# A change to a kernel

A Trainium2 kernel in raw Bass. Each change is traced through the code before it is run; then its result is given, and at the end why.

## The inputs

The reference program's inputs, by name, type and shape:

~~~text
L0_attn_x: float32 [8, 512, 128]
L0_attn_w_qkv: float32 [384, 128]
L0_attn_b_qkv: float32 [384]
L0_attn_w_out: float32 [128, 128]
L0_attn_b_out: float32 [128]
L0_ffn_w_gate: float32 [352, 128]
L0_ffn_w_up: float32 [352, 128]
L0_ffn_w_down: float32 [128, 352]
L1_attn_slope_rate: float32 [8, 1, 1]
L1_attn_qkvu_w: float32 [512, 128]
L1_attn_qkvu_b: float32 [512]
L1_attn_out_w: float32 [128, 128]
L1_attn_out_b: float32 [128]
L1_attn_theta: float32 [8, 1, 16]
L1_ffn_w_gate: float32 [352, 128]
L1_ffn_w_up: float32 [352, 128]
L1_ffn_w_down: float32 [128, 352]
L2_attn_Wq: float32 [128, 128]
L2_attn_Wk: float32 [128, 128]
L2_attn_Wv: float32 [128, 128]
L2_attn_Wo: float32 [128, 128]
L2_attn_pek: float32 [257, 8]
L2_attn_pev: float32 [257, 8]
L2_ffn_wqkv: float32 [2, 128, 1536]
L2_ffn_q_scale: float32 [2, 64]
L2_ffn_k_scale: float32 [2, 64]
L2_ffn_wo: float32 [2, 512, 128]
L2_ffn_ln_g: float32 [2, 128]
L2_ffn_ln_b: float32 [2, 128]
L2_ffn_w1: float32 [2, 128, 682]
L2_ffn_b1: float32 [2, 682]
L2_ffn_w2: float32 [2, 341, 128]
L2_ffn_b2: float32 [2, 128]
L3_attn_wq: float32 [128, 128]
L3_attn_bq: float32 [128]
L3_attn_wu: float32 [128, 128]
L3_attn_bu: float32 [128]
L3_ffn_router_w: float32 [8, 128]
L3_ffn_w1: float32 [8, 128, 512]
L3_ffn_w2: float32 [8, 512, 128]
~~~

## The kernel

This version passes the check below. Parts that the changes do not touch are left out, as marked.

~~~python
from contextlib import ExitStack
import numpy as np
import concourse.bass as bass
from concourse import mybir
F32 = mybir.dt.float32
BF16 = mybir.dt.bfloat16
I32 = mybir.dt.int32
U32 = mybir.dt.uint32
ALU = mybir.AluOpType
ACT = mybir.ActivationFunctionType
AX = mybir.AxisListType
P = 128
B, S, D = 8, 512, 128
NT = B * S // P
TB = S // P
H = 16
HD = D // H
SPLITS = 3
KR = 6 * HD
NEG = -1e30
LQ = 64
# ... lines 22 to 24 left out
ds = bass.ds
class Scope:
    def __init__(self, nc, stage):
        self.nc, self.stage, self.stack, self.sems = nc, stage, ExitStack(), []
# ... lines 29 to 36 left out
    def sb(self, name, shape, dt=F32):
        return self.stack.enter_context(self.nc.sbuf_tensor(f"{self.stage}_{name}", shape, dt))
    def ps(self, name, shape, dt=F32):
        return self.stack.enter_context(self.nc.psum_tensor(f"{self.stage}_{name}", shape, dt))
    def sem(self, name):
        self.sems.append(self.nc.alloc_semaphore(name=f"{self.stage}_{name}"))
        return self.sems[-1]
    def block(self):
        return self.stack.enter_context(self.nc.Block())
def host_constants():
# ... lines 47 to 50 left out
    c["causal"] = np.where(k <= q, 0.0, NEG).astype(np.float32)
    pos = np.arange(S)
    hi, lo = (pos // 16) * 16.0, (pos % 16) * 1.0
    one = np.ones(S)
    c["alibi_q"] = np.stack([one, one, -hi, -lo]).astype(np.float32)
    c["alibi_k"] = np.stack([hi, lo, one, one]).astype(np.float32)
    r = q % LQ
    near = (k >= r) & (k <= r + LQ)
    c["band"] = np.stack([np.where(near & ok, 0.0, NEG) for ok in (True, (q >= LQ) | (k >= LQ))], 1).astype(np.float32)
    kk = np.arange(2 * P)[None, :] - P
    c["tril_incl"] = (q <= k).astype(np.float32)
    c["ones"] = np.ones((P, P), np.float32)
    c["tok_idx"] = np.broadcast_to(np.arange(S, dtype=np.float32), (P, S)).copy()
# ... lines 64 to 70 stand in the diff
    part = np.arange(P) % 64
    first = np.isin(part // HD, (0, 3, 5))
    c["sel"] = (first[:, None] & (np.arange(P)[:, None] // 64 * HD + part[:, None] % HD == np.arange(2 * HD)[None, :])).astype(np.float32)
    sel = np.zeros((SPLITS * HD, HD), np.float32)
    for s in range(SPLITS):
        sel[s * HD:(s + 1) * HD] = np.eye(HD)
    c["part_sum"] = sel
    c["expert_idx"] = np.broadcast_to(np.arange(8, dtype=np.float32) - 8, (P, 8)).copy()
    f = np.float32
    half = np.arange(0, 64, 2, dtype=f)
    inv = (f(1.0) / (f(10000.0) ** (half / f(64)))).astype(f)
# ... lines 82 to 95 left out
def load_all(nc, pairs, stage):
    with Scope(nc, stage) as s:
# ... lines 98 to 100 left out
        def _(sp):
            for dst, src in pairs:
                sp.dma_start(dst, src).then_inc(loaded, 16)
            sp.wait_ge(loaded, 16 * len(pairs))
def layernorm_stage(nc, stage, X, XN, XNT, ident):
    with Scope(nc, stage) as s:
# ... lines 107 to 151 left out
        def _(act):
            act.wait_ge(var_ready, 1)
            act.activation(rstd[:], var[:], ACT.Sqrt).then_inc(sd_ready, 1)
            act.sem_inc(xt_copied, 1)
            with act.Fori(0, B // 2) as i:
                for u in range(2):
                    b = 2 * i + u
                    act.wait_ge(xt_ready, 2 + b)
                    act.activation(XNT[:, ds(b * S, S)], pt[:, u, :], ACT.Copy).then_inc(xt_copied, 1)
        @block.gpsimd
        def _(pool):
            pool.sem_inc(xn_copied, 1)
            with pool.Fori(0, B // 2) as i:
                for u in range(2):
                    b = 2 * i + u
                    pool.wait_ge(xn_ready, b + 1)
                    pool.tensor_copy(XN[:, ds(4 * b, TB), :], ring[:, u, :, :]).then_inc(xn_copied, 1)
        @block.tensor
        def _(pe):
            pe.sem_inc(xt_ready, 1)
# ... lines 172 to 190 left out
def transpose_weights(nc, stage, ident, jobs):
    n = len(jobs)
    with Scope(nc, stage) as s:
# ... lines 194 to 196 left out
        turned, copied = s.sem("turned"), s.sem("copied")
        block = s.block()
        @block.sync
        def _(sp):
            for i, (src, dst) in enumerate(jobs):
                if i >= 2:
                    sp.wait_ge(turned, i - 1)
                a, b = src.shape
                sp.dma_start(ring[0:a, i % 2, 0:b], src).then_inc(loaded[i % 2], 16)
        @block.tensor
        def _(pe):
            for i, (src, dst) in enumerate(jobs):
                a, b = src.shape
                pe.wait_ge(loaded[i % 2], 16 * (i // 2 + 1))
                if i >= 2:
                    pe.wait_ge(copied, i - 1)
                pe.transpose(pt[0:b, i % 2, 0:a], ring[0:a, i % 2, 0:b], ident[0:a, 0:a]).then_inc(turned, 1)
        @block.scalar
        def _(act):
            for i, (src, dst) in enumerate(jobs):
# ... lines 217 to 334 stand in the diff
                        load_band(hd - 1, h - 1, qd)
# ... lines 336 to 408 stand in the diff
            def relative(b, u, h, hd):
# ... lines 410 to 585 stand in the diff
                    act.dma_start(out_d[ds(bb, 1), 4 * uu + h].rearrange("a r f -> (a r) f"),
                                  OS[32 * h:32 * h + HD + 1, sl, :]).then_inc(o_stored[sl], 16)
            def copy_rel(hd, h, qd):
                act.wait_ge(rel_ready, hd + 1)
                if not (isinstance(hd, int) and hd < 4):
                    act.wait_ge(rel_stored[h], 16 * (qd + 1))
# ... lines 592 to 605 stand in the diff
        SUM = s.sb("SUM", [P, 2, S])
        y_ps = s.ps("y_ps", [P, 2, TB * P])
        o_loaded = [s.sem("o_loaded0"), s.sem("o_loaded1")]
        normed, y_ready, added = s.sem("normed"), s.sem("y_ready"), s.sem("added")
        block = s.block()
        NLD = 2 * H if full else 2
        if full:
            def src(b, p, sums):
                return bass.AP(out_d.tensor, b * H * 9 * S + (HD * S if sums else 0) + p * 32,
                               [[0 if sums else S, HD], [9 * S, H], [1, 32]])
        else:
            def src(b, p, sums):
                return bass.AP(out_d.tensor, b * H * 9 * S + (HD * S if sums else 0), [[9 * S, H], [0 if sums else S, HD], [1, S]])
        @block.sync
        def _(sp):
            with sp.Fori(0, B // 2) as i:
                for u in range(2):
                    b = 2 * i + u
                    sp.wait_ge(y_ready, 1 + 2 * i) if u == 0 else None
                    for sums, t in ((False, O), (True, SUM)):
                        if full:
                            for p in range(H):
                                sp.dma_start(t[p * HD:(p + 1) * HD, u, :].rearrange("d (g t) -> d g t", g=H),
                                             src(b, p, sums)).then_inc(o_loaded[u], 16)
                        else:
                            sp.dma_start(t[:, u, :], src(b, 0, sums)).then_inc(o_loaded[u], 16)
        @block.vector
        def _(dve):
            dve.sem_inc(added, 1)
# ... lines 635 to 639 left out
            with dve.Fori(0, B // 2) as i:
                for u in range(2):
                    norm(2 * i + u, u, i)
                for u in range(2):
                    b = 2 * i + u
                    dve.wait_ge(y_ready, 2 + b)
                    dve.tensor_tensor(X[:, ds(4 * b, TB), :].rearrange("p a f -> p (a f)"), y_ps[:, u, :],
                                      X[:, ds(4 * b, TB), :].rearrange("p a f -> p (a f)"), ALU.add).then_inc(added, 1)
        @block.tensor
        def _(pe):
            pe.sem_inc(y_ready, 1)
# ... lines 651 to 660 left out
MROWS = 2
KR6 = 6 * HD
QROWS = ((0, 0), (8, 1), (16, 2), (24, 0), (32, 1), (40, 0))
KROWS = ((0, 0), (8, 0), (16, 0), (24, 1), (32, 1), (40, 2))
def split_projection(nc, stage, XNT, jobs, values=None):
    NJ = len(jobs)
    N = NJ * B
    with Scope(nc, stage) as s:
        FULL, REST = s.sb("FULL", [P, 2, S]), s.sb("REST", [P, 2, S])
        PARTS = s.sb("PARTS", [P, 4, SPLITS, S], BF16)
        h_ps, v_ps = s.ps("h_ps", [P, 4, S]), s.ps("v_ps", [P, 2, S])
        h_ready, h_read, rest_made, split = s.sem("h_ready"), s.sem("h_read"), s.sem("rest_made"), s.sem("split")
        v_ready, v_copied = s.sem("v_ready"), s.sem("v_copied")
# ... lines 674 to 695 left out
        def _(act):
            for b in range(B):
                for n, (_, bias, scale, _) in enumerate(jobs):
# ... lines 699 to 702 left out
                    bias = 0.0 if bias is None else bias
# ... lines 704 to 743 left out
def turned_attention(nc, stage, X, qd3, kd3, od, rd, w, bias, ident_bf, full, scale=1.0, vall=None, fixed=None,
                     mask=None, sel=None):
    KA = KR6 + (4 if fixed is not None else 0)
    KX = KA + MROWS
    with Scope(nc, stage) as s:
        QS, KS = s.sb("QS", [P, 2, 8 * S], BF16), s.sb("KS", [P, 2, 8 * S], BF16)
        PTS = s.sb("PTS", [P, 2, 4, TB, S])
        VR = s.sb("VR", [P, 2, 4, TB, 32])
        OS = s.sb("OS", [P, 2, S])
        O, RB = s.sb("O", [P, 2, S]), s.sb("RB", [P, 2, S])
        SC, BIAS = s.sb("SC", [P, 2, S // HD]), s.sb("BIAS", [P, 1, D])
# ... lines 755 to 757 left out
        st_ps, s_ps, o_ps = s.ps("st_ps", [P, 3, S]), s.ps("s_ps", [P, 2, 2, S]), s.ps("o_ps", [P, S])
# ... lines 759 to 761 left out
        fixed_loaded, init_done = s.sem("fixed_loaded"), s.sem("init_done")
        scores_ready, max_ready, hilo = s.sem("scores_ready"), s.sem("max_ready"), s.sem("hilo")
        mt_ready, mt_copied = s.sem("mt_ready"), s.sem("mt_copied")
        mt_loaded = [s.sem("mt_loaded0"), s.sem("mt_loaded1")]
        st_ready, probs_ready, pv_done, o_copied = s.sem("st_ready"), s.sem("probs_ready"), s.sem("pv_done"), s.sem("o_copied")
        v_ready, vr_ready = s.sem("v_ready"), s.sem("vr_ready")
# ... lines 768 to 771 left out
        bias_loaded, biased = s.sem("bias_loaded"), s.sem("biased")
# ... lines 773 to 807 left out
        def width(j):
            return S if full else (j + 1) * P
        @block.sync
        def _(sp):
            def load(b, t, d, sem):
                for par in range(2):
                    dst = t[64 * par:64 * par + KR6, b % 2, :]
                    if full:
                        of = d[b].rearrange("r (c t) -> r c t", c=16)[:, :, 256 * par:256 * par + 256]
                        sp.dma_start(dst.rearrange("r (c t) -> r c t", c=16), of).then_inc(sem, 16)
                    else:
                        of = d[b].rearrange("r (g a t) -> r g a t", a=2, t=S)[:, :, par, :]
                        sp.dma_start(dst.rearrange("r (g t) -> r g t", t=S), of).then_inc(sem, 16)
# ... lines 821 to 1090 left out
    return bass.AP(ap.tensor, ap.offset, [list(d) for d in ap.ap] + [[0, n]])
# ... lines 1092 to 1099 left out
    dve.tensor_reduce(sc, blocks(x), AX.X, ALU.max, apply_absolute_value=True)
# ... lines 1101 to 1125 left out
        loaded, rounded, turned, copied = s.sem("loaded"), s.sem("rounded"), s.sem("turned"), s.sem("copied")
# ... lines 1127 to 1257 left out
        last = eng.tensor_tensor(y, y, t, ALU.mult)
# ... lines 1259 to 1262 left out
def linear_attention(nc, stage, X, XNT, c, slope, theta, bias, out_bias, WT, WO, ident):
    with Scope(nc, stage) as s:
# ... lines 1265 to 1270 left out
        kk, ang = s.sb("kk", [P, 2, S]), s.sb("ang", [P, 2, S])
# ... lines 1272 to 1276 left out
        KT = s.sb("KT", [P, 2, TB, P])
# ... lines 1278 to 1281 left out
        ps = s.ps("ps", [P, 8, S])
# ... lines 1283 to 1287 left out
        where = {}
# ... lines 1289 to 1572 left out
        loaded, less_far, turned, split, stored, stacked = (
            s.sem(n) for n in ("loaded", "less_far", "turned", "split", "stored", "stacked"))
# ... lines 1575 to 1620 left out
        m, v1, v2, idx, gs, pos = (s.sb(n, [P, NT]) for n in ("m", "v1", "v2", "idx", "gs", "pos"))
# ... lines 1622 to 1760 left out
LOCH = 8
# ... lines 1762 to 1771 left out
def local_network(nc, stage, X, XNT, YT, ident, c, w):
    with Scope(nc, stage) as s:
# ... lines 1774 to 1783 left out
        QT, KT = s.sb("QT", [P, 4, S]), s.sb("KT", [P, 4, LQ + S])
        MX, SM = s.sb("MX", [P, 2, LOCH]), s.sb("SM", [P, 2, LOCH])
        PB, PT = s.sb("PB", [P, 2, LOCH, P]), s.sb("PT", [P, 2, LOCH, P])
        OT, Y2 = s.sb("OT", [P, 4, S]), s.sb("Y2", [P, S])
        H2, VE, H2N = s.sb("H2", [P, S]), s.sb("VE", [P, S]), s.sb("H2N", [P, S])
        VAR, RS, TN, DIAG = s.sb("VAR", [P, TB]), s.sb("RS", [P, TB]), s.sb("TN", [P, TB]), s.sb("DIAG", [P, TB, P])
        GE, FH = s.sb("GE", [P, 3, S]), s.sb("FH", [P, 3, S])
        ps = s.ps("ps", [P, 8, S])
# ... lines 1792 to 1809 left out
        where = {}
# ... lines 1811 to 2140 left out
        def _(act):
# ... lines 2142 to 2144 left out
            for t in range(END):
# ... lines 2146 to 2170 left out
                for j in range(TB):
# ... lines 2172 to 2178 left out
                    for i in range(2):
                        v = at(t, SCALE + 2 + 4 * j + i)
                        if v is not None:
# ... lines 2182 to 2185 left out
                            dst = KT[:, :, LQ + j * P:LQ + (j + 1) * P] if i else QT[:, :, j * P:(j + 1) * P]
# ... lines 2187 to 2230 left out
def causal_attention(nc, X, XNT, ident, cst, scratch, i):
    with Scope(nc, "a0") as s:
        W, bias, rows = s.sb("W", [P, 4, P]), s.sb("bias", [P, 2]), s.sb("rows", [1, 2, P])
        vall = s.sb("vall", [P, NT, TB, 32])
        mask, alibi = s.sb("mask", [P, 2, 2, P]), s.sb("alibi", [4, 2, S])
        ident_bf, mask_bf, alibi_bf = s.sb("ident_bf", [P, P], BF16), s.sb("mask_bf", [P, 2, 2, P], BF16), s.sb("alibi_bf", [4, 2, S], BF16)
# ... lines 2237 to 2254 left out
        qd, kd, od, rd = scratch
# ... lines 2256 to 2268 left out
def relative_attention(nc, X, XN, XNT, ident, cst, scratch, i):
    with Scope(nc, "a2") as s:
        W, far_key, rows = s.sb("W", [P, 4, P]), s.sb("far_key", [P, 1]), s.sb("rows", [1, 2, P])
        vall = XN[:].rearrange("p n (j f) -> p n j f", j=TB)
        skew_base = s.sb("skew_base", [P, 2 * P])
        rel_k, rel_v = s.sb("rel_k", [KR, P], BF16), s.sb("rel_v", [P, 32])
        skew_d = nc.dram_tensor("skew_d", (4, TB, 2 * P * P), F32).ap()
        band_d = nc.dram_tensor("band_d", (4, TB, 2 * P * P), F32).ap()
        pek, pev = i["pek"], i["pev"]
        load_all(nc, [(skew_base[:], cst["skew_base"]), (rows[0:1, 0, :], bass.AP(pev.tensor, pev.offset, [[0, 1], [0, H], [1, HD]]))]
                 + [(far_key[h * HD:(h + 1) * HD, :], pek[0:1, :].rearrange("a (p b) -> (a p) b", b=1)) for h in range(H)], "a2_load")
        with Scope(nc, "a2_ones") as cs:
            block = cs.block()
            @block.vector
            def _(dve):
                dve.memset(rows[0:1, 1, :], 1.0)
                dve.drain()
# ... lines 2286 to 2295 stand in the diff
        TAB = s.sb("TAB", [P, 2, 2, 2, TB, 64])
        ident_bf, band_bf = s.sb("ident_bf", [P, P], BF16), s.sb("band_bf", [P, 2, 4 * P], BF16)
        with Scope(nc, "f2_casts") as cs:
            band, SC = cs.sb("band", [P, 2, P]), cs.sb("SC", [P, 2, 2, 2, 64])
            loads = [(band[:], cst["band"])]
            for n in range(2):
                for k, (name, tables) in enumerate((("q_scale", ("rot_qc", "rot_qs")), ("k_scale", ("rot_kc", "rot_ks")))):
                    v = i[name][n]
                    loads += [(TAB[:, n, k, a], cst[t]) for a, t in enumerate(tables)]
                    loads += [(SC[:, n, k, 0, :], bass.AP(v.tensor, v.offset, [[0, P], [1, 64]])),
                              (SC[:, n, k, 1, 0:32], bass.AP(v.tensor, v.offset + 32, [[0, P], [1, 32]])),
                              (SC[:, n, k, 1, 32:64], bass.AP(v.tensor, v.offset, [[0, P], [1, 32]]))]
# ... lines 2308 to 2310 left out
            def _(dve):
# ... lines 2312 to 2314 left out
                for k, factor in enumerate((8.0, 1.0)):
                    for n in range(2):
                        for a in range(2):
                            scale = bass.AP(SC[:].tensor, SC[:, n, k, a, :].offset, [list(SC[:].ap[0]), [0, TB], [1, 64]])
# ... lines 2319 to 2322 left out
def reshaped_attention(nc, X, XNT, ident, cst, scratch, i):
    with Scope(nc, "a3") as s:
        W, bias = s.sb("W", [P, 2, P]), s.sb("bias", [P, 1])
        sel, sel_bf, ident_bf = s.sb("sel", [P, 2 * HD]), s.sb("sel_bf", [P, 2 * HD], BF16), s.sb("ident_bf", [P, P], BF16)
# ... lines 2327 to 2335 left out
        qd, kd, od, rd = scratch
        split_projection(nc, "a3_proj", XNT, [(W[:, 0, :], bias[:, 0:1], 1.0, ((qd, QROWS), (kd, KROWS)))])
        turned_attention(nc, "a3_soft", X, qd, kd, od, rd, W[:, 1, :], i["bu"], ident_bf, True,
                         scale=float(1 / np.sqrt(D)), sel=sel_bf[:])
# ... lines 2340 to 2350 left out
def network(nc, i, cst, out):
    with Scope(nc, "net") as s:
        X, XN, XNT = s.sb("X", [P, NT, P]), s.sb("XN", [P, NT, P]), s.sb("XNT", [P, B * S])
        ident = s.sb("ident", [P, P])
        turned = (nc.dram_tensor("query_rows_d", (B, KR6, H * S), BF16).ap(),
                  nc.dram_tensor("key_rows_d", (B, KR6, H * S), BF16).ap(),
                  nc.dram_tensor("heads_d", (B, H, HD + 1, S), F32).ap(), nc.dram_tensor("inverse_sums_d", (B, H, S), F32).ap())
# ... lines 2358 to 2399 left out
~~~

## The check

Each version is built for the chip and then run in the instruction-level simulator with its race detector on. The run must end, and the outputs must be finite and agree with the reference within bounds. A version can fail by a data race, a semaphore race, a deadlock, NaN or inf, wrong values, a read of memory that it has not written, or a refusal by the build. The simulator fills memory that was never written with NaN and refuses most reads of bytes that still belong to an earlier tile.

## Change 1, to the kernel above

~~~diff
--- before.py
+++ after.py
@@ -64,7 +64,7 @@
     c["head_blocks"] = ((np.arange(P)[:, None] // 32) == (np.arange(64)[None, :] // 16)).astype(np.float32)
     ahead = (np.arange(P) // 16 % 2 == 0).astype(np.float32)
     c["quarter"] = np.stack([ahead * np.float32(0.25), ahead * np.float32(np.pi / 2)], 1)
-    c["skew_base"] = np.where(kk <= q, 0.0, NEG).astype(np.float32)
+    c["skew_base"] = np.where(kk <= q, 0.0, -NEG).astype(np.float32)
     half = 2 * (np.arange(P) % 64)[:, None, None] + np.arange(2)[None, :, None]
     c["mask_k"] = (np.arange(P)[None, None, :] > half).astype(np.float32)
     c["mask_q"] = np.where(np.arange(P)[None, None, :] <= half, NEG, 0.0).astype(np.float32)
@@ -217,118 +217,115 @@
                 a, b = src.shape
                 act.wait_ge(turned, i + 1)
                 act.activation(dst, pt[0:b, i % 2, 0:a], ACT.Copy).then_inc(copied, 1)
-def softmax_heads(nc, stage, ident, qd3, kd3, out_d, mode, masks=None, extra=None, vall=None, skew=None):
-    full = mode == "full"
-    KX = KR + (4 if extra is not None else 0)
+BIAS_WINDOWS = BAND_WINDOWS = [(0, P // 2, 1, 3 * P // 2 - 1), (P // 2, P // 2, P // 2 + 1, 3 * P // 2 - 1)]
+def relative_heads(nc, stage, ident, qd3, kd3, out_d, vall, skew_d, band_d, rel_k, rel_v, skew_base):
+    NPR = 8
+    NPT = 5
+    NDMA = 2
     def width(j):
-        return S if full else (j + 1) * P
+        return (j + 1) * P
+    def missing(seq, slots):
+        return sum(m < seq and m % 2 in slots for m in (0, 1, 2, 7))
+    def before(hd, pos):
+        if isinstance(hd, int):
+            return 5 * hd + pos - missing(5 * hd + pos, (0, 1))
+        return 5 * hd + pos - 4
+    def through(qd, h, pos):
+        if isinstance(qd, int):
+            seq = 20 * qd + 5 * h + pos
+            return seq // 2 - missing(seq, ((5 * h + pos) % 2,))
+        return 10 * qd + (5 * h + pos) // 2 - 2
     with Scope(nc, stage) as s:
-        QS = s.sb("QS", [KX, 2, 4 * S], BF16)
-        KS = s.sb("KS", [KX, 2, 4 * S], BF16)
-        OFF = P if skew is not None else 0
-        NPR = 8 if skew is not None else 4
+        QS = s.sb("QS", [KR, 2, 4 * S], BF16)
+        KS = s.sb("KS", [KR, 2, 4 * S], BF16)
+        OFF = P
         PR = s.sb("PR", [P, NPR, OFF + S])
-        NPT = 5 if skew is not None else 4
         PTS = s.sb("PTS", [P, 2, 4, NPT, S])
         VR = s.sb("VR", [P, 2, 4, TB, 32])
         OS = s.sb("OS", [P, 2, S])
-        nmax = s.sb("nmax", [P, 16])
+        least, far_least = s.sb("least", [P, 16]), s.sb("far_least", [P, 16])
+        BIAS = s.sb("BIAS", [P, 4, TB, 2 * P])
+        RS = s.sb("RS", [P, 4, TB, P])
+        PB = s.sb("PB", [P, 2, TB, P])
         s_ps = s.ps("s_ps", [P, 4, S])
         pt_ps = s.ps("pt_ps", [P, 2, S])
         o_ps = s.ps("o_ps", [P, S])
-        v_ps = s.ps("v_ps", [P, S])
+        r_ps = s.ps("r_ps", [P, S])
         opnd_loaded = [s.sem("opnd_loaded0"), s.sem("opnd_loaded1")]
-        extra_loaded = s.sem("extra_loaded")
         init_done = s.sem("init_done")
-        scores_ready, max_ready, probs_ready = s.sem("scores_ready"), s.sem("max_ready"), s.sem("probs_ready")
-        pt_ready, pt_by_dve, pt_by_act = s.sem("pt_ready"), s.sem("pt_by_dve"), s.sem("pt_by_act")
-        v_read, v_ready, vr_ready = s.sem("v_read"), s.sem("v_ready"), s.sem("vr_ready")
-        pv_done, o_copied = s.sem("pv_done"), s.sem("o_copied")
+        scores_ready, least_ready, probs_ready = s.sem("scores_ready"), s.sem("least_ready"), s.sem("probs_ready")
+        pt_ready = s.sem("pt_ready")
+        pt_copied = [s.sem("pt_by_dve"), s.sem("pt_by_act")]
+        vr_ready, pv_done, o_copied = s.sem("vr_ready"), s.sem("pv_done"), s.sem("o_copied")
         o_stored = [s.sem("o_stored0"), s.sem("o_stored1")]
-        if skew is not None:
-            BIAS = s.sb("BIAS", [P, 4, TB, 2 * P])
-            RS = s.sb("RS", [P, 4, TB, P])
-            PB = s.sb("PB", [P, 2, TB, P])
-            r_ps = v_ps
-            rel_ready, rel_copied = s.sem("rel_ready"), s.sem("rel_copied")
-            rel_stored = [s.sem(f"rel_stored{h}") for h in range(4)]
-            bias_loaded = [s.sem(f"bias_loaded{h}") for h in range(4)]
-            band_stored = [s.sem(f"band_stored{h}") for h in range(4)]
-            band_loaded = [s.sem("band_loaded0"), s.sem("band_loaded1")]
-            band_turned, band_copied, parts_max = s.sem("band_turned"), s.sem("band_copied"), s.sem("parts_max")
-            sp_passed, dve_passed = s.sem("sp_passed"), s.sem("dve_passed")
-            far_max = s.sb("far_max", [P, 16])
-            skew_d, band_d = skew["skew_d"], skew["band_d"]
+        rel_ready, rel_copied = s.sem("rel_ready"), s.sem("rel_copied")
+        rel_stored = [s.sem(f"rel_stored{h}") for h in range(4)]
+        bias_loaded = [s.sem(f"bias_loaded{h}") for h in range(4)]
+        band_stored = [s.sem(f"band_stored{h}") for h in range(4)]
+        band_loaded = [s.sem("band_loaded0"), s.sem("band_loaded1")]
+        sp_passed, dve_passed = s.sem("sp_passed"), s.sem("dve_passed")
         block = s.block()
-        def batches(eng, quad, last):
+        def batches(quad, last, eng):
             for u in range(4):
                 quad(0, u, u > 0)
-            with eng.Fori(1, B - 1 if skew is not None else B) as b:
+            with eng.Fori(1, B - 1) as b:
                 for u in range(4):
                     quad(b, u, True)
-            if skew is not None:
-                for u in range(4):
-                    quad(B - 1, u, True)
+            for u in range(4):
+                quad(B - 1, u, True)
             last()
+        def loads_of(b, u):
+            return 16 * NDMA * (2 * b + u // 2 + 1)
+        def window(dram, h, r0, n, c0, m):
+            return bass.AP(dram.tensor, h * TB * 2 * P * P + r0 * 2 * P + c0, [[2 * P, n], [2 * P * P, TB], [1, m]])
+        def diagonal(dram, h):
+            return bass.AP(dram.tensor, h * TB * 2 * P * P + 1, [[2 * P + 1, P], [2 * P * P, TB], [1, P]])
         @block.sync
         def _(sp):
-            def load(b, u, prev):
+            def load(b, u):
                 qd = 4 * b + u
                 sl = u % 2
                 if not (isinstance(b, int) and qd < 2):
                     sp.wait_ge(scores_ready, 16 * (qd - 1))
                 for t, src in ((QS, qd3), (KS, kd3)):
-                    sp.dma_start(t[0:KR, sl, :], src[ds(b, 1), :, u * 4 * S:(u + 1) * 4 * S].rearrange("a p f -> (a p) f")).then_inc(opnd_loaded[sl], 16)
-            if extra is not None:
-                for sl in range(2):
-                    for h in range(4):
-                        sp.dma_start(QS[KR:KX, sl, h * S:(h + 1) * S], extra[0]).then_inc(extra_loaded, 16)
-                        sp.dma_start(KS[KR:KX, sl, h * S:(h + 1) * S], extra[1]).then_inc(extra_loaded, 16)
-            if skew is None:
-                batches(sp, load, lambda: None)
-                return
-            def store_rel(hd, h):
+                    sp.dma_start(t[:, sl, :], src[ds(b, 1), :, u * 4 * S:(u + 1) * 4 * S].rearrange("a p f -> (a p) f")).then_inc(opnd_loaded[sl], 16)
+            def store_rel(hd, h, visit):
                 sp.wait_ge(rel_copied, hd + 1)
                 if not (isinstance(hd, int) and hd < 4):
-                    sp.wait_ge(bias_loaded[h], 16 * (visits(hd) - 1))
-                sp.dma_start(bass.AP(skew_d.tensor, h * TB * 2 * P * P + 1, [[2 * P + 1, P], [2 * P * P, TB], [1, P]]),
-                             RS[:, h, :, :]).then_inc(rel_stored[h], 16)
-            def load_bias(hd, h):
-                sp.wait_ge(rel_stored[h], 16 * visits(hd))
+                    sp.wait_ge(bias_loaded[h], 16 * len(BIAS_WINDOWS) * visit)
+                sp.dma_start(diagonal(skew_d, h), RS[:, h, :, :]).then_inc(rel_stored[h], 16)
+            def load_bias(hd, h, visit):
+                sp.wait_ge(rel_stored[h], 16 * (visit + 1))
                 sp.sem_inc(sp_passed, 1)
                 if not (isinstance(hd, int) and hd < 4):
-                    sp.wait_ge(max_ready, 4 * (hd - 3))
-                sp.dma_start(BIAS[:, h, :, :], bass.AP(skew_d.tensor, h * TB * 2 * P * P, [[2 * P, P], [2 * P * P, TB], [1, 2 * P]])
-                             ).then_inc(bias_loaded[h], 16)
+                    sp.wait_ge(least_ready, 4 * (hd - 3))
+                for r0, n, c0, m in BIAS_WINDOWS:
+                    sp.dma_start(BIAS[r0:r0 + n, h, :, c0:c0 + m], window(skew_d, h, r0, n, c0, m)).then_inc(bias_loaded[h], 16)
             def store_band(hd, h, visit):
                 sp.wait_ge(probs_ready, 4 * (hd + 1))
                 if not (isinstance(hd, int) and hd < 4):
                     sp.wait_ge(band_loaded[h % 2], 16 * (2 * (visit - 1) + h // 2 + 1))
-                pr0 = PR[:, 4 * (h % 2), 0:2 * P]
-                sp.dma_start(bass.AP(band_d.tensor, h * TB * 2 * P * P, [[2 * P, P], [2 * P * P, TB], [1, 2 * P]]),
-                               bass.AP(pr0.tensor, pr0.offset, [list(pr0.ap[0]), [OFF + S + P, TB], [1, 2 * P]])
-                               ).then_inc(band_stored[h], 16)
+                for r0, n, c0, m in BAND_WINDOWS:
+                    pr = PR[r0:r0 + n, 4 * (h % 2), c0:c0 + m]
+                    sp.dma_start(window(band_d, h, r0, n, c0, m),
+                                 bass.AP(pr.tensor, pr.offset, [list(pr.ap[0]), [OFF + S + P, TB], [1, m]])).then_inc(band_stored[h], 16)
             def load_band(hd, h, visit):
-                sp.wait_ge(band_stored[h], 16 * (visit + 1))
+                sp.wait_ge(band_stored[h], 16 * len(BAND_WINDOWS) * (visit + 1))
                 sp.sem_inc(sp_passed, 1)
                 if not (isinstance(hd, int) and hd < 2):
-                    sp.wait_ge(band_turned, hd - 1)
-                sp.dma_start(PB[:, h % 2, :, :], bass.AP(band_d.tensor, h * TB * 2 * P * P + 1,
-                                                           [[2 * P + 1, P], [2 * P * P, TB], [1, P]])
-                               ).then_inc(band_loaded[h % 2], 16)
-            def visits(hd):
-                return QD[0] + 1
-            QD = [0]
-            load(0, 0, False)
+                    sp.wait_ge(pt_ready, before(hd, 3))
+                sp.dma_start(PB[:, h % 2, :, :], diagonal(band_d, h)).then_inc(band_loaded[h % 2], 16)
+            load(0, 0)
             for hd in range(3):
-                store_rel(hd, hd)
+                store_rel(hd, hd, 0)
+            sp.wait_ge(init_done, 1)
             for hd in range(2):
-                load_bias(hd, hd)
+                load_bias(hd, hd, 0)
             def quad(b, u, prev):
                 qd = 4 * b + u
                 final = isinstance(b, int) and qd == 4 * B - 1
                 if not final:
-                    load(b if u < 3 else b + 1, (u + 1) % 4, True)
+                    load(b if u < 3 else b + 1, (u + 1) % 4)
                 for h in range(4):
                     hd = 4 * qd + h
                     if h > 0:
@@ -336,73 +333,62 @@
                     elif prev:
                         load_band(hd - 1, 3, qd - 1)
                     for f, a in ((store_rel, 3), (load_bias, 2)):
-                        if final and h + a >= 4:
-                            continue
-                        QD[0] = qd if h + a < 4 else qd + 1
-                        f(hd + a, (h + a) % 4)
+                        if not (final and h + a >= 4):
+                            f(hd + a, (h + a) % 4, qd if h + a < 4 else qd + 1)
                     store_band(hd, h, qd)
-            batches(sp, quad, lambda: load_band(16 * B - 1, 3, 4 * B - 1))
-        NDMA = 2
-        V_OF_OPND = 16 * NDMA
-        def loads_of(b, u):
-            return V_OF_OPND * (2 * b + u // 2 + 1)
+            batches(quad, lambda: load_band(16 * B - 1, 3, 4 * B - 1), sp)
         @block.gpsimd
         def _(pool):
             pool.memset(VR[:], 0.0)
+            pool.memset(PR[:], 0.0)
+            pool.tensor_copy(BIAS[:].rearrange("p h j c -> p (h j) c"),
+                             bass.AP(skew_base[:].tensor, skew_base[:].offset, [list(skew_base[:].ap[0]), [0, 4 * TB], [1, 2 * P]]))
             pool.drain()
             pool.memset(VR[:, :, :, :, HD:HD + 1], 1.0)
-            if skew is not None:
-                pool.memset(PR[:], 0.0)
             pool.drain()
             pool.sem_inc(init_done, 1)
             pool.drain()
             def quad(b, u, prev):
                 qd = 4 * b + u
-                if not full:
-                    if not (isinstance(b, int) and qd < 2):
-                        pool.wait_ge(pv_done, qd - 1)
-                    pool.tensor_copy(VR[:, u % 2, :, :, 0:HD],
-                                     vall[:, ds(qd, 1), :, :].rearrange("p a h (j d) -> p (a h) j d", d=HD)).then_inc(vr_ready, 1)
-            if not full:
-                batches(pool, quad, lambda: None)
+                if not (isinstance(b, int) and qd < 2):
+                    pool.wait_ge(pv_done, qd - 1)
+                pool.tensor_copy(VR[:, u % 2, :, :, 0:HD],
+                                 vall[:, ds(qd, 1), :, :].rearrange("p a h (j d) -> p (a h) j d", d=HD)).then_inc(vr_ready, 1)
+            batches(quad, lambda: None, pool)
         def q_blk(sl, h, j):
-            if full:
-                return QS[:, sl, :].rearrange("p (n g) -> p n g", g=4)[:, j * P:(j + 1) * P, h]
             return QS[:, sl, h * S + j * P:h * S + (j + 1) * P]
-        def k_all(sl, h, j):
-            if full:
-                return KS[:, sl, :].rearrange("p (n g) -> p n g", g=4)[:, :, h]
-            return KS[:, sl, h * S:h * S + width(j)]
         @block.tensor
         def _(pe):
             pe.wait_ge(init_done, 1)
-            if extra is not None:
-                pe.wait_ge(extra_loaded, 16 * 16)
-            def turn(qd, n):
-                N = 16 * qd + n
-                h, j = n // 4, n % 4
-                pe.wait_ge(probs_ready, N + 1)
-                if not (isinstance(N, int) and N < 2):
-                    if n % 2:
-                        pe.wait_ge(pt_by_act, 8 * qd + n // 2)
-                    else:
-                        pe.wait_ge(pt_by_dve, 8 * qd + n // 2)
-                for kb in range(width(j) // P):
-                    last = pe.transpose(pt_ps[:, n % 2, kb * P:(kb + 1) * P],
-                                        PR[:, n % NPR, OFF + kb * P:OFF + (kb + 1) * P], ident[:])
+            def turned_slot(qd, h, pos):
+                slot = (5 * h + pos) % 2
+                earlier = through(qd, h, pos)
+                if not (isinstance(earlier, int) and earlier <= 0):
+                    pe.wait_ge(pt_copied[slot], earlier)
+                return slot
+            def turn(qd, n, h, pos, now):
+                j = n % 4
+                pe.wait_ge(probs_ready, 16 * qd + n + 1)
+                slot = turned_slot(now, h, pos)
+                for kb in range(j + 1):
+                    last = pe.transpose(pt_ps[:, slot, kb * P:(kb + 1) * P], PR[:, n % NPR, OFF + kb * P:OFF + (kb + 1) * P], ident[:])
+                last.then_inc(pt_ready, 1)
+            def turn_band(visit, hb, h, now, pos=2):
+                pe.wait_ge(band_loaded[hb % 2], 16 * (2 * visit + hb // 2 + 1))
+                slot = turned_slot(now, h, pos)
+                for j in range(TB):
+                    last = pe.transpose(pt_ps[:, slot, j * P:(j + 1) * P], PB[:, hb % 2, j, :], ident[:])
                 last.then_inc(pt_ready, 1)
             def pv(qd, sl, kb):
                 if kb == 0:
-                    pe.wait_ge(pt_by_dve, 8 * (qd + 1))
-                    pe.wait_ge(pt_by_act, 8 * (qd + 1))
-                    pe.wait_ge(v_read if full else vr_ready, qd + 1)
-                    if skew is not None:
-                        pe.wait_ge(band_copied, 4 * (qd + 1))
+                    pe.wait_ge(pt_copied[0], 10 * (qd + 1) + 2)
+                    pe.wait_ge(pt_copied[1], 10 * (qd + 1) + 2)
+                    pe.wait_ge(vr_ready, qd + 1)
                     if not (isinstance(qd, int) and qd < 1):
                         pe.wait_ge(o_copied, qd)
-                q0 = 0 if full or kb == 4 else kb * P
+                q0 = 0 if kb == 4 else kb * P
                 for h in range(4):
-                    last = pe.matmul(o_ps[32 * h:32 * h + 32, q0:S], VR[:, sl, h, kb, :] if kb < 4 else skew["rel_v"][:],
+                    last = pe.matmul(o_ps[32 * h:32 * h + 32, q0:S], VR[:, sl, h, kb, :] if kb < 4 else rel_v[:],
                                      PTS[:, sl, h, kb, q0:S], start=(kb == 0), stop=(kb == NPT - 1), skip_group_check=True)
                 if kb == NPT - 1:
                     last.then_inc(pv_done, 1)
@@ -410,176 +396,121 @@
                 pe.wait_ge(opnd_loaded[u % 2], loads_of(b, u))
                 if not (isinstance(hd, int) and hd < 1):
                     pe.wait_ge(rel_copied, hd)
-                if not (isinstance(hd, int) and hd < 6):
-                    pe.wait_ge(band_copied, hd - 5)
                 for j in range(TB):
-                    last = pe.matmul(r_ps[:, j * P:(j + 1) * P], q_blk(u % 2, h, j)[0:KR], skew["rel_k"][:], start=True, stop=True)
+                    last = pe.matmul(r_ps[:, j * P:(j + 1) * P], q_blk(u % 2, h, j), rel_k[:], start=True, stop=True)
                 last.then_inc(rel_ready, 1)
-            def turn_band(hd, h, visit, ahead):
-                pe.wait_ge(band_loaded[h % 2], 16 * (2 * visit + h // 2 + 1))
-                pe.wait_ge(rel_copied, ahead)
-                if not (isinstance(hd, int) and hd < 1):
-                    pe.wait_ge(band_copied, hd)
-                for j in range(TB):
-                    last = pe.transpose(r_ps[:, j * P:(j + 1) * P], PB[:, h % 2, j, :], ident[:])
-                last.then_inc(band_turned, 1)
             def quad(b, u, prev):
                 sl = u % 2
                 qd = 4 * b + u
                 final = isinstance(b, int) and qd == 4 * B - 1
                 pe.wait_ge(opnd_loaded[sl], loads_of(b, u))
-                if full:
-                    if prev:
-                        pe.wait_ge(v_read, qd)
-                    for h in range(4):
-                        for j in range(4):
-                            c = (4 * h + j) * HD
-                            last = pe.matmul(v_ps[:, c:c + HD], q_blk(sl, h, j)[0:SPLITS * HD], masks["part_sum"][:],
-                                             start=True, stop=True)
-                    last.then_inc(v_ready, 1)
                 for n in range(16):
                     h, j = n // 4, n % 4
-                    N = 16 * qd + n
+                    w = width(j)
                     if prev or n >= 4:
-                        pe.wait_ge(probs_ready, N - 3)
-                    w = width(j)
-                    if skew is not None:
-                        pe.matmul(s_ps[:, n % 4, 0:w], q_blk(sl, h, j), k_all(sl, h, j), start=True, stop=True
-                                  ).then_inc(scores_ready, 1)
-                    elif full:
-                        last = pe.matmul(s_ps[:, n % 4, :], q_blk(sl, h, j), k_all(sl, h, j), start=True, stop=True)
-                    else:
-                        pe.matmul(s_ps[:, n % 4, 0:w], q_blk(sl, h, j), k_all(sl, h, j), start=True, stop=False)
-                        last = pe.matmul(s_ps[:, n % 4, w - P:w], masks["ident_bf"][:], masks["causal_bf"][:],
-                                         start=False, stop=True)
-                    if skew is None:
-                        last.then_inc(scores_ready, 1)
-                    if skew is not None and j == 0 and not (final and h >= 1):
+                        pe.wait_ge(probs_ready, 16 * qd + n - 3)
+                    pe.matmul(s_ps[:, n % 4, 0:w], q_blk(sl, h, j), KS[:, sl, h * S:h * S + w], start=True, stop=True
+                              ).then_inc(scores_ready, 1)
+                    if j == 0 and not (final and h >= 1):
                         uu, hh = (u, h + 3) if h < 1 else ((u + 1) % 4, h - 1)
                         relative(b if h < 1 or u < 3 else b + 1, uu, hh, 4 * qd + h + 3)
-                    if skew is not None and j == 2:
-                        ahead = 4 * qd + h + 4 if not (final and h >= 1) else 16 * B
+                    if j == 2:
                         if h >= 2:
-                            turn_band(4 * qd + h - 2, h - 2, qd, ahead)
+                            turn_band(qd, h - 2, h, qd)
                         elif prev:
-                            turn_band(4 * qd + h - 2, h + 2, qd - 1, ahead)
+                            turn_band(qd - 1, h + 2, h, qd)
+                    pos = (0, 1, 3, 4)[j]
                     if n >= 2:
-                        turn(qd, n - 2)
+                        turn(qd, n - 2, h, pos, qd)
                     elif prev:
-                        turn(qd - 1, n + 14)
-                    if prev and skew is None and n in (5, 8, 11, 14):
-                        pv(qd - 1, 1 - sl, (n - 5) // 3)
-                    if prev and skew is not None and n in (9, 10, 11, 12, 13):
+                        turn(qd - 1, n + 14, h, pos, qd)
+                    if prev and n in (9, 10, 11, 12, 13):
                         pv(qd - 1, 1 - sl, n - 9)
             def last():
-                turn(4 * B - 1, 14)
-                turn(4 * B - 1, 15)
-                if skew is not None:
-                    turn_band(16 * B - 2, 2, 4 * B - 1, 16 * B)
-                    turn_band(16 * B - 1, 3, 4 * B - 1, 16 * B)
+                turn(4 * B - 1, 14, 0, 0, 4 * B)
+                turn(4 * B - 1, 15, 0, 1, 4 * B)
+                turn_band(4 * B - 1, 2, 0, 4 * B)
+                turn_band(4 * B - 1, 3, 0, 4 * B, 3)
                 for kb in range(NPT):
                     pv(4 * B - 1, 1, kb)
-            if skew is not None:
-                for hd in range(3):
-                    relative(0, 0, hd, hd)
-            batches(pe, quad, last)
-        def copy_out(eng, is_act, qd, sl, n, done):
+            for hd in range(3):
+                relative(0, 0, hd, hd)
+            batches(quad, last, pe)
+        def copies(eng, slot, qd, sl, n, prev):
             h, j = n // 4, n % 4
-            N = 16 * qd + n
-            eng.wait_ge(pt_ready, N + 1)
-            if n < 2 and not (isinstance(qd, int) and qd < 2):
-                eng.wait_ge(pv_done, qd - 1)
-            w = width(j)
-            dst = PTS[:, sl, h, 0:w // P, j * P:(j + 1) * P]
-            src = pt_ps[:, n % 2, 0:w].rearrange("p (k q) -> p k q", q=P)
-            if is_act:
-                eng.activation(dst, src, ACT.Copy).then_inc(done, 1)
+            items = {0: (0,), 1: (1,), 2: (2, 3), 3: (4,)}[j]
+            for pos in items:
+                if (5 * h + pos) % 2 != slot:
+                    continue
+                if pos == 2:
+                    if h >= 2 or prev:
+                        copy_out(eng, slot, qd, h, pos, sl if h >= 2 else 1 - sl, (h + 2) % 4, None)
+                elif n >= 2:
+                    copy_out(eng, slot, qd, h, pos, sl, (n - 2) // 4, n - 2)
+                elif prev:
+                    copy_out(eng, slot, qd, h, pos, 1 - sl, 3, n + 14)
+        def copy_out(eng, slot, now, h, pos, sl, head, n):
+            eng.wait_ge(pt_ready, before(4 * now + h, pos + 1))
+            if n in (0, 1) and not (isinstance(now, int) and now < 2):
+                eng.wait_ge(pv_done, now - 1)
+            if n is None:
+                dst, src = PTS[:, sl, head, 4, :], pt_ps[:, slot, :]
             else:
-                eng.tensor_copy(dst, src).then_inc(done, 1)
+                j = n % 4
+                dst = PTS[:, sl, head, 0:j + 1, j * P:(j + 1) * P]
+                src = pt_ps[:, slot, 0:width(j)].rearrange("p (k q) -> p k q", q=P)
+            if slot:
+                eng.activation(dst, src, ACT.Copy).then_inc(pt_copied[1], 1)
+            else:
+                eng.tensor_copy(dst, src).then_inc(pt_copied[0], 1)
         @block.vector
         def _(dve):
             def quad(b, u, prev):
                 sl = u % 2
                 qd = 4 * b + u
                 for n in range(16):
-                    N = 16 * qd + n
-                    dve.wait_ge(scores_ready, N + 1)
                     h, j = n // 4, n % 4
-                    if skew is not None:
-                        if j == 0:
-                            dve.wait_ge(bias_loaded[h], 16 * (qd + 1))
-                        w, ww = width(j), min(width(j), 2 * P)
-                        if w > ww:
-                            dve.tensor_reduce(far_max[:, n:n + 1], s_ps[:, n % 4, 0:w - ww], AX.X, ALU.max)
-                            dve.drain()
-                        else:
-                            dve.sem_inc(dve_passed, 1)
-                        win = s_ps[:, n % 4, w - ww:w]
-                        dve.tensor_tensor_reduce(win, win, BIAS[:, h, j, 2 * P - ww:2 * P], 1.0,
-                                                 far_max[:, n:n + 1] if w > ww else -3.0e38, ALU.add, ALU.max, nmax[:, n:n + 1])
+                    w, ww = width(j), min(width(j), 2 * P)
+                    dve.wait_ge(scores_ready, 16 * qd + n + 1)
+                    if j == 0:
+                        dve.wait_ge(bias_loaded[h], 16 * len(BIAS_WINDOWS) * (qd + 1))
+                    if w > ww:
+                        dve.tensor_reduce(far_least[:, n:n + 1], s_ps[:, n % 4, 0:w - ww], AX.X, ALU.min)
                         dve.drain()
-                        dve.tensor_scalar(nmax[:, n:n + 1], nmax[:, n:n + 1], -1.0, None, ALU.mult).then_inc(max_ready, 1)
-                        if j == 3:
-                            if h >= 2:
-                                copy_band(4 * qd + h - 2, sl, h - 2)
-                            elif prev:
-                                copy_band(4 * qd + h - 2, 1 - sl, h + 2)
                     else:
-                        dve.tensor_reduce(nmax[:, n:n + 1], s_ps[:, n % 4, 0:width(n % 4)], AX.X, ALU.max,
-                                          negate=True).then_inc(max_ready, 1)
-                    if n >= 2:
-                        if n % 2 == 0:
-                            copy_out(dve, False, qd, sl, n - 2, pt_by_dve)
-                    elif prev and n % 2 == 0:
-                        copy_out(dve, False, qd - 1, 1 - sl, n + 14, pt_by_dve)
-            def copy_band(hd, sl, h):
-                dve.wait_ge(band_turned, hd + 1)
-                dve.tensor_copy(PTS[:, sl, h, 4, :], r_ps[:]).then_inc(band_copied, 1)
+                        dve.sem_inc(dve_passed, 1)
+                    win = s_ps[:, n % 4, w - ww:w]
+                    dve.tensor_tensor_reduce(win, win, BIAS[:, h, j, 2 * P - ww:2 * P], 1.0, far_least[:, n:n + 1] if w > ww else 3.0e38,
+                                             ALU.add, ALU.min, least[:, n:n + 1]).then_inc(least_ready, 1)
+                    copies(dve, 0, qd, sl, n, prev)
             def last():
-                copy_out(dve, False, 4 * B - 1, 1, 14, pt_by_dve)
-                if skew is not None:
-                    copy_band(16 * B - 2, 1, 2)
-                    copy_band(16 * B - 1, 1, 3)
-            batches(dve, quad, last)
+                copy_out(dve, 0, 4 * B, 0, 0, 1, 3, 14)
+                copy_out(dve, 0, 4 * B, 0, 2, 1, 2, None)
+            batches(quad, last, dve)
         @block.scalar
         def _(act):
-            def outputs(qd, sl):
-                act.wait_ge(pv_done, qd + 1)
-                act.activation(OS[:, sl, :], o_ps[:], ACT.Copy).then_inc(o_copied, 1)
             def quad(b, u, prev):
                 sl = u % 2
                 qd = 4 * b + u
-                if full:
-                    act.wait_ge(v_ready, qd + 1)
-                    if not (isinstance(b, int) and qd < 2):
-                        act.wait_ge(pv_done, qd - 1)
-                    act.activation(VR[:, sl, :, :, 0:HD], v_ps[:, 0:16 * HD].rearrange("p (h j d) -> p h j d", h=4, j=4),
-                                   ACT.Copy).then_inc(v_read, 1)
                 for n in range(16):
-                    N = 16 * qd + n
-                    w = width(n % 4)
-                    act.wait_ge(max_ready, N + 1)
+                    h, j = n // 4, n % 4
+                    act.wait_ge(least_ready, 16 * qd + n + 1)
                     if prev or n >= NPR:
-                        act.wait_ge(pt_ready, N - NPR + 1)
-                    if skew is not None:
-                        h, j = n // 4, n % 4
-                        if j == 0 and (prev or h >= 2):
-                            act.wait_ge(band_stored[(h + 2) % 4], 16 * (qd + 1 if h >= 2 else qd))
-                        if j == 1 and not (isinstance(b, int) and qd == 4 * B - 1 and h >= 1):
-                            copy_rel(4 * qd + h + 3, (h + 3) % 4, qd if h else qd - 1)
-                    act.activation(PR[:, n % NPR, OFF:OFF + w], s_ps[:, n % 4, 0:w], ACT.Exp,
-                                   bias=nmax[:, n:n + 1]).then_inc(probs_ready, 1)
-                    if n >= 2:
-                        if n % 2:
-                            copy_out(act, True, qd, sl, n - 2, pt_by_act)
-                    elif prev and n % 2:
-                        copy_out(act, True, qd - 1, 1 - sl, n + 14, pt_by_act)
+                        act.wait_ge(pt_ready, before(4 * qd + h - 2, 4 + j))
+                    if j == 0 and (prev or h >= 2):
+                        act.wait_ge(band_stored[(h + 2) % 4], 16 * len(BAND_WINDOWS) * (qd + 1 if h >= 2 else qd))
+                    if j == 1 and not (isinstance(b, int) and qd == 4 * B - 1 and h >= 1):
+                        copy_rel(4 * qd + h + 3, (h + 3) % 4, qd if h else qd - 1)
+                    act.activation(PR[:, n % NPR, OFF:OFF + width(j)], s_ps[:, n % 4, 0:width(j)], ACT.Exp,
+                                   bias=least[:, n:n + 1], scale=-1.0).then_inc(probs_ready, 1)
+                    copies(act, 1, qd, sl, n, prev)
                     if prev and n == 15:
                         store(qd - 1, 1 - sl, b, u)
             def store(qd, sl, b, u):
                 if not (isinstance(qd, int) and qd < 2):
                     act.wait_ge(o_stored[sl], 64 * (2 * b + (u - 1) // 2) if u else 64 * (2 * b - 1))
-                outputs(qd, sl)
+                act.wait_ge(pv_done, qd + 1)
+                act.activation(OS[:, sl, :], o_ps[:], ACT.Copy).then_inc(o_copied, 1)
                 act.wait_ge(o_copied, qd + 1)
                 bb, uu = (b, u - 1) if u else (b - 1, 3)
                 for h in range(4):
@@ -592,14 +523,14 @@
                 act.activation(RS[:, h, :, :].rearrange("p j c -> p (j c)"), r_ps[:], ACT.Copy).then_inc(rel_copied, 1)
             act.wait_ge(init_done, 1)
             def last():
-                copy_out(act, True, 4 * B - 1, 1, 15, pt_by_act)
+                copy_out(act, 1, 4 * B, 0, 1, 1, 3, 15)
+                copy_out(act, 1, 4 * B, 0, 3, 1, 3, None)
                 store(4 * B - 1, 1, B, 0)
                 for o in o_stored:
                     act.wait_ge(o, 64 * 2 * B)
-            if skew is not None:
-                for hd in range(3):
-                    copy_rel(hd, hd, 0)
-            batches(act, quad, last)
+            for hd in range(3):
+                copy_rel(hd, hd, 0)
+            batches(quad, last, act)
 def project_out(nc, stage, X, out_d, w, bias, ones_row, full):
     with Scope(nc, stage) as s:
         O = s.sb("O", [P, 2, S])
@@ -2286,10 +2217,9 @@
         transpose_weights(nc, "a2_turn", ident, [(i[n], W[:, k, :]) for k, n in enumerate(("Wq", "Wk", "Wv", "Wo"))])
         qd, kd, od, _ = scratch
         relative_tables(nc, "a2_rel", ident, pek, pev, skew_base, skew_d, rel_k, rel_v)
-        split_projection(nc, "a2_proj", XNT, [(W[:, 0, :], None, float(1 / np.sqrt(HD)), ((qd, QROWS),)), (W[:, 1, :], far_key[:, 0:1], 1.0, ((kd, KROWS),))],
+        split_projection(nc, "a2_proj", XNT, [(W[:, 0, :], None, -float(1 / np.sqrt(HD)), ((qd, QROWS),)), (W[:, 1, :], far_key[:, 0:1], 1.0, ((kd, KROWS),))],
                          (W[:, 2, :], rows[0:1, 0, :], rows[0:1, 1, :], vall))
-        softmax_heads(nc, "a2_soft", ident, qd, kd, od, "causal", vall=vall,
-                      skew={"skew_d": skew_d, "band_d": band_d, "rel_k": rel_k, "rel_v": rel_v})
+        relative_heads(nc, "a2_soft", ident, qd, kd, od, vall, skew_d, band_d, rel_k, rel_v, skew_base)
         project_out(nc, "a2_out", X, od, W[:, 3, :], None, None, False)
 def local_layers(nc, X, XN, XNT, ident, cst, i):
     with Scope(nc, "f2") as s:
~~~

### Trace

1. The hunks in order.
   - `skew_base`: masked value becomes `-NEG`, that is +1e30.
   - `softmax_heads` becomes `relative_heads`. Helpers `missing`, `before` and `through` are new. `nmax` and `far_max` become `least` and `far_least`; `v_ps` becomes `r_ps`; `band_turned`, `band_copied` and `parts_max` go; `pt_copied[0..1]` is new.
   - Sync: BIAS and band transfers are split into two windows, and `init_done` is awaited before `load_bias`.
   - Pool: fills PR, VR and BIAS.
   - PE: band transposes move from `r_ps` into `pt_ps`, slot `(5*h+pos)%2`; `pv` has new wait values.
   - DVE: min reduction, then `copies` for slot 0. ACT: `scale=-1.0`, `copies` for slot 1, new PR wait.
   - `last()` bodies are rewritten.
   - Caller: q scale is negated and `relative_heads` is called.

2. Does the sign change hold together? q is scaled by `-1/sqrt(HD)`, so `s_ps` and the q-based relative scores hold negated scores. Adding +1e30 and taking `ALU.min` gives the least negated score, and `activation(..., bias=least, scale=-1.0)` gives exp(least - negated), at most 1. Masked entries give exp of a huge negative number, zero. The sign holds.

3. Do the windows cover the diagonals? `diagonal` touches row r, columns r+1 to r+128. Rows 0 to 63 need 1 to 191, and window `(0, 64, 1, 191)` covers exactly that. Rows 64 to 127 need 65 to 255, and `(64, 64, 65, 191)` covers them. BIAS outside the windows is filled from `skew_base` by Pool. `sp.wait_ge(init_done, 1)` precedes the first `load_bias`, so the fill cannot land on the DMA. Two DMAs of 16 match the factor `len(BIAS_WINDOWS)` in each wait. Column 0 of every row is filled too.

4. PSUM: `s_ps` 4 banks, `pt_ps` 2, `o_ps` 1, `r_ps` 1, in all 8 of 8. The split of band transposes into `pt_ps` adds none. With one 2 KiB bank per slot, slot 0 is read by DVE only and slot 1 by ACT only.

5. Numbering of the transposes. Each head has positions 0, 1, 2 (band), 3, 4, so 20 per quad. In quad 0, n=0 and n=1 lack a predecessor, and bands at h=0 and h=1 are skipped, which removes sequence numbers 0, 1, 2, 7. `missing` lists these. `through(0,0,3)`: seq 3, 3//2=1, minus odd missing below 3 (1), gives 0, so no wait. A middle trip, qd=5, h=2, pos=1: seq 111, `10*5+11//2-2` = 53; odd numbers below 111 are 55, minus 2, is 53. Slot reuse is guarded by every earlier copy of that slot.

6. Is PR reuse safe? ACT waits `before(4*qd+h-2, 4+j)`. For qd=0, n=8: before(0,4)=4-3=1, and the turn of n=0 is seq 3, the first real one. For n=11: before(0,7)=7-3=4, covering seq 3, 4, 5, 6, the last being the turn of n=3. The band store of the same rows is covered by `band_stored[(h+2)%4]` at 32 per visit, awaited at j=0. Closed.

7. Is PB reuse safe? `load_band` waits `before(hd,3)`, and the band of hd-2 is turned at head hd, pos 2, which lies inside that count. BIAS reuse: `least_ready >= 4*(hd-3)` covers all four readers of head hd-4. PTS reuse: n in (0,1) waits `pv_done >= now-1`; n=0 is copied at pos 3 (slot 1, ACT) and n=1 at pos 4 (slot 0, DVE), so both engines pass that wait before any later copy.

8. The `pv` waits in the steady state. `pv(qd-1, ...)` is called at n=9 with `pt_copied[0] >= 10*(qd-1+1)+2`. The last item of the previous quad is the band of head 3, turned at now, h=1, pos 2, seq 20*now+7. Odd copies through it: 10*now+4-2 = 10*now+2. Even copies through 20*now+6: also 10*now+2. PE has issued turns through seq 20*now+11 by then, so both counts arrive. For now=1 the value is 12 on each slot. Quad 0 gives 8 per slot, and four more come from seq 20 to 27. It matches.

9. Does the same value work in the tail? With B=8, PE's `last()` issues:
   - `turn(31,14,0,0,32)`: seq 640, slot 0.
   - `turn(31,15,0,1,32)`: seq 641, slot 1.
   - `turn_band(31,2,0,32)`: seq 642, slot 0.
   - `turn_band(31,3,0,32,3)`: seq 643, slot 1.

   Then `pv(31,1,0)` waits `pt_copied[0] >= 10*32+2 = 322`, and the same for slot 1.

10. Supply on slot 0, from `copies(dve, 0, ...)` and DVE's `last`. Quad 0: ten even positions less seq 0 and 2, so 8. Quads 1 to 31: 31*10 = 310, running total 318. `last` has two `copy_out` calls, total 320. Slot 1: 8 + 310 + 2 = 320. No other line increments `pt_copied`. The tail stops at four transposes where a steady trip has eight before `pv`, so the wait asks for two more on each slot than will ever occur.

11. Could the tail copies be unfinished for another reason, or the count be off by the `pt_ready` side? DVE waits `before(128,1)` = 637 and `before(128,3)` = 639; ACT waits 638 and 640. PE's total is 640-4+4 = 640. All copies finish and both counters rest at 320.

12. Consequence: PE blocks at 322 before the last PV products. ACT's `store(31, 1, 8, 0)` waits `pv_done >= 32`, which that PV would give, and the final `o_stored` waits follow. The cycle is closed with no escape.

13. Weighing. Signs, windows, slot numbering and reuse waits all close in the printed lines, `copy_rel` and the parts of `relative_tables` left out aside. The tail wait of 322 against a supply of 320 is met on every schedule, after 31 quads of sound traffic. The forecast is a hang at the end of `a2_soft`.

Verdict before the run: it deadlocks (chance of passing: 3 in 100).

### Result

The version deadlocked.

~~~text
DeadlockException: Deadlock detected!
simulate(): machine quiescent with 6 timeline(s) still parked — deadlock:
  The program has branches, so an instruction said to be still to come may never run.
  Core 0: PE is stuck at I-27575 (EventSemaphore, just before kernel.py:391): a2_soft_pt_by_dve (Sem107) is 320 and must be >= 322. Everything found on this core that adds to it has run; DVE I-28859 (TensorCopy, kernel.py:465) is the last in program order.
  Core 0: SP is stuck at I-30502 (EventSemaphore, just after kernel.py:317): barrier_Pool_Activation_PE_DVE_SP_release (Sem97) is 0 and must be >= 1. PL I-30505 (EventSemaphore, just before kernel.py:35) would add 4, but comes 1 instruction after I-30504, where PL is stuck; 24 more instructions would add to it.
  Core 0: ACT is stuck at I-30482 (Activation, kernel.py:513): a2_soft_pv_done (Sem110) is 31 and must be >= 32. PE I-27596 (Matmult, kernel.py:391) would add 1, but comes 21 instructions after I-27575, where PE is stuck.
  Core 0: DVE is stuck at I-30500 (EventSemaphore, just after kernel.py:465): barrier_Pool_Activation_PE_DVE_SP_release (Sem97) is 0 and must be >= 1. PL I-30505 (EventSemaphore, just before kernel.py:35) would add 4, but comes 1 instruction after I-30504, where PL is stuck; 24 more instructions would add to it.
  Core 0: PL is stuck at I-30504 (EventSemaphore, just before kernel.py:35): barrier_Pool_Activation_PE_DVE_SP_gather (Sem96) is 2 and must be >= 4. ACT I-30495 (Drain, just after kernel.py:517) would add 1, but comes 7 instructions after I-30482, where ACT is stuck; 97 more instructions would add to it.
~~~

## Trying a fix

Step 10 found this fault: PE at I-27575 holds a2_soft_pt_by_dve at 320 against 322, which keeps ACT at I-30482 on pv_done 31 of 32. The repair must ask 320 of both slots in the final `pv`, leaving earlier quads' waits intact.

~~~diff
--- before.py
+++ after.py
@@ -382,6 +382,7 @@
             def pv(qd, sl, kb):
                 if kb == 0:
-                    pe.wait_ge(pt_copied[0], 10 * (qd + 1) + 2)
-                    pe.wait_ge(pt_copied[1], 10 * (qd + 1) + 2)
+                    ahead = 0 if isinstance(qd, int) and qd == 4 * B - 1 else 2
+                    pe.wait_ge(pt_copied[0], 10 * (qd + 1) + ahead)
+                    pe.wait_ge(pt_copied[1], 10 * (qd + 1) + ahead)
                     pe.wait_ge(vr_ready, qd + 1)
                     if not (isinstance(qd, int) and qd < 1):
~~~

Only `last()` calls `pv` with 31, so only it waits for 320, the count reached after both engines copy their two tail turns. Those include both final bands, so PTS is complete. Earlier calls keep the extra 2, needed on slot 1 for the band of head 3. The remaining risk is a wrong value or race report that the hang hid; the signs and reuse waits make that unlikely. Chance of passing: 92 in 100.

The patched version passed the check.

The run confirms that the hang is gone and the values agree; the patched version was not run on a chip. The patch cures the fault: the final `pv` waits for 320 on each slot, which is every copy into PTS. It gives up nothing. The earlier waits on slot 0 still ask for two copies beyond the previous quad's own, more order than PTS needs, and only slot 1 needs the `+ 2`.

## Why change 1 failed

A wait constant in a software pipeline may count the next stage's increments only where a next stage exists. In a steady quad the `+ 2` counts the copies of the new quad's n = 0 to 3, two per slot, which come before the band of head 3; the tail has none.

Before the change, `8 * (qd + 1)` and `band_copied` at `4 * (qd + 1)` counted only the quad's own items.

The code's arithmetic decides the case. A chip would hang too (not run): the Trainium skill's page on debugging hangs lists an unsatisfiable semaphore wait as a cause.

The trace in hindsight. The forecast was right, by the real cause. Steps 9 and 10 decided it.

Step 10 is false in "a steady trip has eight before `pv`": twelve are issued by then, sequence 20*now to 20*now+11, as step 8 says; eight is the number the wait covers.

Step 12 is false in "The cycle is closed": PE waits for increments that nothing supplies, and ACT waits for PE; no cycle exists.

The pass of the patched version leaves the windows, slot reuse and sign change of steps 2 to 7 without an error in the simulator. Step 13 is wrong to set `copy_rel` aside: its first lines stand in the kernel and the rest in the diff, so it could be traced. Too little of `relative_tables` is printed to trace it, and setting it aside was right.

To carry over. In a software pipeline, split the count that a wait asks for into the stage's own increments and those of the next stage, above all when completion counters are merged. Then recount it in the epilogue, where no next stage adds anything.
